# A change to a kernel

A Trainium2 kernel in raw Bass for eight cores. Each change is traced through the code before it is run; then its result is given, and at the end why.

## The inputs

The reference program's inputs, by name, type and shape, before any split over the cores:

~~~text
x: float32 [8, 112, 512]
ctx_2048: float32 [8, 375, 512]
mask_Bx1xSxS2_ff0: float32 [8, 1, 112, 375]
L0_xattn_ln1_scale: float32 [512]
L0_xattn_ln1_offset: float32 [512]
L0_xattn_wq1: float32 [512, 2048]
L0_xattn_bq1: float32 [2048]
L0_xattn_wk1: float32 [512, 2048]
L0_xattn_bk1: float32 [2048]
L0_xattn_wv1: float32 [512, 2048]
L0_xattn_bv1: float32 [2048]
L0_xattn_wo1: float32 [2048, 512]
L0_xattn_bo1: float32 [512]
L0_xattn_bias_k1: float32 [1, 1, 16, 128]
L0_xattn_bias_v1: float32 [1, 1, 16, 128]
L0_xattn_ln2_scale: float32 [512]
L0_xattn_ln2_offset: float32 [512]
L0_xattn_wq2: float32 [512, 2048]
L0_xattn_bq2: float32 [2048]
L0_xattn_wk2: float32 [512, 2048]
L0_xattn_bk2: float32 [2048]
L0_xattn_wv2: float32 [512, 2048]
L0_xattn_bv2: float32 [2048]
L0_xattn_wo2: float32 [2048, 512]
L0_xattn_bo2: float32 [512]
L0_xattn_bias_k2: float32 [1, 1, 16, 128]
L0_xattn_bias_v2: float32 [1, 1, 16, 128]
L0_xattn_ln_mlp_scale: float32 [512]
L0_xattn_ln_mlp_offset: float32 [512]
L0_xattn_w_fc1: float32 [512, 2048]
L0_xattn_b_fc1: float32 [2048]
L0_xattn_w_fc2: float32 [2048, 512]
L0_xattn_b_fc2: float32 [512]
L1_xattn_Wq: float32 [512, 512]
L1_xattn_bq: float32 [512]
L1_xattn_Wk: float32 [512, 128]
L1_xattn_bk: float32 [128]
L1_xattn_Wv: float32 [512, 128]
L1_xattn_bv: float32 [128]
L1_xattn_Wo: float32 [512, 512]
L1_xattn_bo: float32 [512]
L1_xattn_gamma: float32 [512]
L1_xattn_beta: float32 [512]
~~~

## The kernel

This version passes the check below. Parts that the changes do not touch are left out, as marked.

~~~python
from contextlib import ExitStack
import numpy as np
import concourse.bass as bass
from concourse import mybir
from concourse.alu_op_type import AluOpType as ALU
F32 = mybir.dt.float32
F32R = mybir.dt.float32r
ACT = mybir.ActivationFunctionType
AX = mybir.AxisListType
CORES = 8
P = 128
S, D = 112, 512
T = 375
T1 = T + 1
C = D // P
LAYERS = 2
H, HD = 16, 128
HG = 4
G = H // HG
GROUPS = LAYERS * G
TILES = [(0, 128), (128, 128), (256, T1 - 256)]
NT = len(TILES)
F = 2048
MG = F // D
KV, HS = 8, 16
J = 4
PAIRS = KV // 2
ORDER = [2 * p + a for a in range(2) for p in range(PAIRS)]
PICK = HS + PAIRS * P
# ... lines 30 to 34 left out
PASSES = ((0, 0), (0, 1), (1, 0))
RAW = 3
KT = 6
PR = 4
PS = 3
TB = 4
P_BK, P_BV, P_BIASK = (i * LAYERS * H for i in range(3))
# ... lines 42 to 46 left out
BODY_BLOCKS = [
    [("Q", 1), ("O", 0), ("V", 1)],
    [("K", 2), ("Q", 2), ("O", 1), ("V", 2)],
    [("K", 3), ("Q", 3), ("O", 2), ("V", 3)],
    [("K", 4), ("O", 3), ("V", 4), ("Q", 4), ("K", 5)],
    [("Q", 5), ("O", 4), ("V", 5)],
    [("K", 6), ("Q", 6), ("O", 5), ("V", 6)],
    [("K", 7), ("Q", 7), ("O", 6), ("V", 7)],
    [("K1", 0), ("O", 7), ("A", 0), ("A", 1)],
]
FIRST_BLOCKS = [("K", 0), ("Q", 0), ("V", 0), ("K", 1)]
LAST_BLOCKS = [("A", 2), ("A", 3), ("B", 0), ("B", 1), ("B", 2), ("B", 3), ("LQ", 0), ("LO", 0)]
BLOCKS = FIRST_BLOCKS + sum(BODY_BLOCKS, []) + LAST_BLOCKS
BLOCK = {name: b for b, name in enumerate(BLOCKS)}
# ... lines 61 to 70 stand in the diff
    n = NT * k + t
    return n if n < PT_TILES else (n - PT_TILES) % J * NT + (n - PT_TILES) // J
def pt_free(k, t):
    return max(0, (NT * k + t - PT_TILES) // J + 1)
def low_count(name, chunk):
    if name in POOL_BLOCKS:
        return "w_lo_pool", 4 * POOL_BLOCKS.index(name) + chunk + 1
    return "w_lo", 4 * DVE_BLOCKS.index(name) + chunk + 1
def slot_of(name):
    return LAST_SLOT.get(name, SLOT.get(name[0]))
def projections():
    order = [("K", 0, h) for h in range(HG)] + [("Q", 0, 0)] + [("V", 0, i) for i in range(NT)]
    for w in range(GROUPS):
        n = w + 1
        keys = [("K", n, h) for h in range(HG)]
# ... lines 86 to 92 stand in the diff
            order += keys + [("V", n, 0), ("V", n, 1), ("Q", n, 0), ("V", n, 2)]
        else:
            order += keys[:2] + [("Q", n, 0)] + keys[2:]
    return order + [("F", m, 0) for m in range(MG)] + [("Q1", 0, 0)]
NUMBER = {name: n for n, name in enumerate(projections())}
def release(name):
    kind, w = name
    if kind == "K":
        return ("proj_mm", NUMBER["K", w - 1, HG - 1] + 1) if w else None
    if kind == "Q":
        return ("proj_mm", NUMBER["Q", w - 1, 0] + 1) if w else None
    if kind == "V":
        return ("proj_mm", NUMBER["V", w - 1, NT - 1] + 1) if w else None
    if kind == "O":
# ... lines 107 to 114 left out
def build(nc, x_d, ctx_d, mask_d, w_d, wv_d, par_d, pick_d, rows_d, qrow_d, vrow_d, gb_d, out_d):
    st = ExitStack()
    with st:
        def sb(name, shape, dt=F32):
            return st.enter_context(nc.sbuf_tensor(name, shape, dt))
        def sem(name):
            return st.enter_context(nc.semaphore(name))
# ... lines 122 to 126 left out
        bank = [st.enter_context(nc.psum_tensor(f"bank{i}", [P, 512], F32)) for i in range(8)]
        proj, s_ps, t_ps, o_ps, y_ps = bank[0:3], bank[3:5], bank[5], bank[6], bank[7]
# ... lines 129 to 131 left out
        hb_s = sb("hb_s", [P, 2, C, S], F32R)
        ctx_raw = sb("ctx_raw", [P, C * T])
        ctx_in = ctx_raw[:, :].rearrange("p (c t) -> p c t", c=C)
        ctx_s = sb("ctx_s", [P, 2, C, T1], F32R)
# ... lines 136 to 144 left out
        qT_s = sb("qT_s", [P, 2, HG, S], F32R)
        q_sb = sb("q_sb", [S, D])
        q_row = sb("q_row", [S, D])
# ... lines 148 to 152 left out
        pick = sb("pick", [P, PICK], F32R)
        wv_s = sb("wv_s", [P, 2, C * P], F32R)
        v_wide = sb("v_wide", [P, NT, KV, 2 * HS])
# ... lines 156 to 168 left out
        wv_raw = p_all[:, PR * PW:PR * PW + C * P]
        pick_raw = p_all[:, PR * PW + C * P:PR * PW + C * P + PICK]
        kT_flat = kT_s[:, :, :, :].rearrange("p s l t -> p (s l t)")
        kh_all = kT_flat[:, 0:PAIRS * T1].rearrange("p (c t) -> p c t", c=PAIRS)
        qh_all = kT_flat[:, PAIRS * T1:PAIRS * (T1 + J * S)].rearrange("p (c j q) -> p c j q", c=PAIRS, j=J)
        g_s = v_s[:, :, :, :].rearrange("p l i n -> p (l i n)")[:, 0:4 * HG * S].rearrange(
            "p (s l f q) -> p s l f q", s=2, l=2, f=HG)
        f_sb = ctx_raw[0:S, 0:2 * D].rearrange("p (s n) -> p s n", s=2)
        g32 = [wide, hT]
        raw_flat = w_raw[:, :, :].rearrange("p s n -> p (s n)")
        pT1 = [raw_flat[:, i * J * S:(i + 1) * J * S] for i in range(PT_TILES - NT)] + [
            ctx_raw[:, i * J * S:(i + 1) * J * S] for i in range(NT)]
        z_sb = hT
        rz_wide = q_sb[:, :].rearrange("s (j k d) -> s j k d", j=J, k=KV)
# ... lines 183 to 189 stand in the diff
            sem(n) for n in ("x_loaded", "par_loaded", "out_stored", "rows_loaded", "q_row_loaded"))
        ctx_loaded = [sem(f"ctx_loaded{c}") for c in range(C)]
        first_loaded = [sem(f"first_loaded{c}") for c in range(C)]
        w_loaded = [sem(f"w_loaded{i}") for i in range(RAW)]
# ... lines 194 to 199 stand in the diff
        (w_hi, ctx_hi, k_hi, v_hi, exp_done, pt_hi, o_hi, q_hi, ht_act, hb_hi, wv_hi, pick_out, k1_hi, gelu_done,
         o_part, qh_act, exp1, pt1_act, z_out) = (
            sem(n) for n in ("w_hi", "ctx_hi", "k_hi", "v_hi", "exp_done", "pt_hi", "o_hi", "q_hi", "ht_act", "hb_hi",
                             "wv_hi", "pick_out", "k1_hi", "gelu_done", "o_part", "qh_act", "exp1", "pt1_act", "z_out"))
        (w_lo, ctx_lo, proj_out, max_done, z_inv, p_norm, pt_lo, o_add, o_lo, q_lo, y_add, ln_step, hn_out, ht_dve,
         hb_lo, wv_lo, g_hi, g_lo, max1_done, pt1_dve, z1_inv, z_wide, o_norm, fin, k1_lo, qh_dve, half_stats) = (
            sem(n) for n in ("w_lo", "ctx_lo", "proj_out", "max_done", "z_inv", "p_norm", "pt_lo", "o_add", "o_lo",                              "q_lo", "y_add", "ln_step", "hn_out", "ht_dve", "hb_lo", "wv_lo", "g_hi", "g_lo", "max1_done",
                             "pt1_dve", "z1_inv", "z_wide", "o_norm", "fin",
                             "k1_lo", "qh_dve", "half_stats"))
        consts, pool_step, kbias, k_col, root, bo_add, pads, w_lo_pool = (
            sem(n) for n in ("consts", "pool_step", "kbias", "k_col", "root", "bo_add", "pads", "w_lo_pool"))
        by_name = {"proj_mm": proj_mm, "y_mm": y_mm, "fc2_mm": fc2_mm, "w_lo": w_lo, "w_lo_pool": w_lo_pool}
        def wait_low(eng, name, chunk=3):
            s, count = low_count(name, chunk)
            eng.wait_ge(by_name[s], count)
        def weight_parts(name, chunk):
            b, cols = BLOCK[name], slice(chunk * D, (chunk + 1) * D)
            return w_split[:, slot_of(name), 0, cols], w_split[:, slot_of(name), 1, cols], w_raw[:, b % RAW, cols]
        def weights(name, lo):
            return w_split[:, slot_of(name), lo, :].rearrange("p (c n) -> p c n", c=4)
        block = st.enter_context(nc.Block())
        @block.sync
        def _(sp):
            w_first = w_d[0].rearrange("p (c n) -> p c n", c=4)
            for c in range(C):
                sp.dma_start(ctx_in[:, c, :], ctx_d[:, c, :]).then_inc(ctx_loaded[c], 16)
                sp.dma_start(w_raw[:, 0, c * D:(c + 1) * D], w_first[:, c, :]).then_inc(first_loaded[c], 16)
# ... lines 227 to 231 left out
            def load_query_row(w):
                if w:
                    sp.wait_ge(proj_out, NUMBER["Q", w - 1, 0] + 1)
                sp.dma_start(q_row[:, :], qrow_d[w:w + 1, :].partition_broadcast(S)).then_inc(q_row_loaded, 16)
            def load(b):
# ... lines 237 to 239 left out
                wait_low(sp, BLOCKS[b - RAW])
# ... lines 241 to 254 left out
            for half in range(2):
                cols = slice(half * D // 2, (half + 1) * D // 2)
                sp.wait_ge(fin, half + 2)
                sp.dma_start(out_d[:, cols], x_sb[:, cols]).then_inc(out_stored, 16)
            sp.wait_ge(out_stored, 32)
        @block.gpsimd
        def _(pool):
            pool.memset(ident[:, :], 0.0).then_inc(pool_step, 1)
            pool.memset(f32(ctx_s[:, :, :, 0:1]), 0.0).then_inc(consts, 1)
# ... lines 264 to 281 left out
            def add_bias_row(i):
                if i == 0:
                    pool.wait_ge(rows_loaded, 16)
                if i < 3:
                    pool.wait_ge(hn_out, i + 1)
                else:
                    pool.wait_ge(ht_mm, 5)
                pool.tensor_tensor(x_sb[:, :], x_sb[:, :], bo[:, i, :], ALU.add).then_inc(bo_add, 1)
# ... lines 290 to 299 stand in the diff
            pool.wait_ge(vbias_loaded, 16)
            pool.tensor_tensor(vbias_in[:, 0, :], vbias_in[:, 0, :], vbias_in[:, 1, :], ALU.subtract).then_inc(pool_step, 1)
            split(("V", 0))
            pool.wait_ge(pool_step, 2)
            pool.tensor_copy(vbias_s[:, 0, :], vbias_in[:, 0, :]).then_inc(pool_step, 1)
            pool.wait_ge(pool_step, 3)
            pool.tensor_tensor(vbias_s[:, 1, :], vbias_in[:, 0, :], f32(vbias_s[:, 0, :]), ALU.subtract).then_inc(pool_step, 1)
            pool.wait_ge(pool_step, 4)
            pool.memset(p_sb[:, 0:PR, T1:PW], 0.0).then_inc(pads, 1)
            add_bias_row(0)
            for w in range(GROUPS):
# ... lines 311 to 317 stand in the diff
                    pool.wait_ge(pick_out, 1)
                    pool.memset(p_sb[:, PR:PS * J, T:PW], 0.0).then_inc(pads, 1)
                    pool.memset(v_wide[:, :, :, :], 0.0).then_inc(pads, 1)
                if w < GROUPS - 1:
                    key_columns(w + 1)
                if w % G == G - 1:
                    inverse_root(w // G + 1)
                    add_bias_row(w // G + 1)
            split(("A", 2))
# ... lines 327 to 333 stand in the diff
        @block.scalar
        def _(act):
            def split(b, c):
                name = BLOCKS[b]
                if b == 0:
                    act.wait_ge(first_loaded[c], 16)
                elif c == 0:
                    act.wait_ge(w_loaded[b % RAW], loads(b))
                    if release(name):
                        s, count = release(name)
                        act.wait_ge(by_name[s], count)
                hi, _, full = weight_parts(name, c)
                act.activation(hi, full, ACT.Copy).then_inc(w_hi, 1)
            def key_hi(w, h):
                n = HG * w + h
                act.wait_ge(proj_mm, NUMBER["K", w, h] + 1)
# ... lines 350 to 352 left out
            def value_hi(w, i):
                rows = TILES[i][1]
                act.wait_ge(proj_mm, NUMBER["V", w, i] + 1)
                after(act, pv_mm, HG * w)
                act.activation(v_s[0:rows, 0, i, :], proj[NUMBER["V", w, i] % 3][0:rows, :], ACT.Copy).then_inc(v_hi, 1)
            def exps(w, h):
                n = HG * w + h
                if n == 0:
                    act.wait_ge(pads, 1)
                act.wait_ge(max_done, n + 1)
                after(act, t_mm, n - PR + 1)
                act.activation(p_sb[:, n % PR, 0:T1], s_ps[n % 2][0:S, 0:T1], ACT.Exp, bias=nmax[:, n % PR:n % PR + 1],
                               accum_out=zsum[:, n % PR:n % PR + 1]).then_inc(exp_done, 1)
            def probs_hi(w, h):
# ... lines 367 to 369 left out
                act.activation(pT_s[:, n % 2, 0, :], t_ps[:, 0:NT * S], ACT.Copy).then_inc(pt_hi, 1)
# ... lines 371 to 376 left out
            def heads_hi(w, pair):
                hs = slice(2 * pair, 2 * pair + 2)
                act.wait_ge(o_add, 2 * w + pair + 1)
                after(act, y_mm, w)
                act.activation(oT_s[:, 0, hs], wide[:, hs, :], ACT.Copy).then_inc(o_hi, 1)
# ... lines 382 to 385 left out
            def input_hi(times):
# ... lines 387 to 390 left out
                for c in range(2):
                    act.activation(hT[:, c, :], t_ps[:, c * S:(c + 1) * S], ACT.Identity, scale=par[:, at + c:at + c + 1],
                                   bias=par[:, at + C + c:at + C + c + 1]).then_inc(ht_act, 1)
                act.wait_ge(ht_act, 2 * (times + 1))
                act.activation(hb_s[:, 0, 0:2, :], hT[:, 0:2, :], ACT.Copy).then_inc(hb_hi, 1)
                act.wait_ge(ht_dve, 2 * (times + 1))
                act.activation(hb_s[:, 0, 2:4, :], hT[:, 2:4, :], ACT.Copy).then_inc(hb_hi, 1)
# ... lines 398 to 409 left out
                def some(first, end):
                    for k in range(first, end):
                        split(base + k // 4, k % 4)
# ... lines 413 to 497 left out
            def keys1_hi(c):
                n = NUMBER["K1", 0, c]
                act.wait_ge(proj_mm, n + 1)
                if c == 0:
                    act.wait_ge(s_mm, HG * GROUPS)
                act.activation(kh_all[:, c, 1:T1], proj[n % 3][:, 1:T1], ACT.Identity,
                               bias=par[:, P_BK1 + c:P_BK1 + c + 1]).then_inc(k1_hi, 1)
            def split_all(name, part=range(4)):
                for c in part:
                    split(BLOCK[name], c)
            def gelus(m):
                act.wait_ge(gt_mm, m + 1)
                after(act, g_lo, m - 1)
                for f in range(HG):
                    act.activation(g32[m % 2][:, f, :], (t_ps, o_ps)[m % 2][:, f * S:(f + 1) * S], ACT.Gelu,
                                   bias=par[:, P_FC1 + HG * m + f:P_FC1 + HG * m + f + 1]).then_inc(gelu_done, 1)
            for c in range(C):
                act.wait_ge(ctx_loaded[c], 16)
                act.activation(ctx_s[:, 0, c, 1:T1], ctx_in[:, c, :], ACT.Copy).then_inc(ctx_hi, 1)
# ... lines 517 to 558 left out
            some(12, 16)
            load_table(0, ACT.Gelu)
            keys1_hi(2)
            split_all(("A", 2))
            input_hi(LAYERS)
# ... lines 564 to 571 stand in the diff
            split_all(("B", 3))
            gelus(3)
            load_table(1, ACT.Exp)
            split_all(("LQ", 0))
            split_all(("LO", 0))
            for half in range(2):
                act.wait_ge(ht_mm, 4 + half)
                act.activation(hb_s[:, 0, 2 * half:2 * half + 2, :], q1_ps[half][:, 0:2 * S].rearrange("p (c q) -> p c q", c=2),
                               ACT.Copy).then_inc(hb_hi, 1)
            for half in range(2):
# ... lines 582 to 591 stand in the diff
                    i = k % PS * J + j
                    act.activation(p_sb[:, i, 0:T], p_sb[:, i, 0:T], ACT.Exp, bias=nmax1[:, i:i + 1], scale=-1.0,
                                   accum_out=zsum1[:, j, ORDER[k]:ORDER[k] + 1]).then_inc(exp1, 1)
            def probs1_out(k, t):
                if (k, t) in PT_ACT:
# ... lines 597 to 605 stand in the diff
            for k in range(KV):
                probs1_out(k, 0)
                if k + 2 < KV:
                    exps1(k + 2, range(0, 3))
                probs1_out(k, 1)
                if k + 2 < KV:
                    exps1(k + 2, range(3, J))
                probs1_out(k, 2)
            act.wait_ge(z_mm, 1)
            act.activation(z_sb[:, :, :], s_ps[0][:, 0:J * S].rearrange("p (j q) -> p j q", j=J), ACT.Copy).then_inc(z_out, 1)
            for half in range(2):
                js = slice(2 * half, 2 * half + 2)
                act.wait_ge(o_norm, half + 1)
                act.activation(oT_s[:, 0, js], wide[:, js, :], ACT.Identity, bias=par[:, P_BV1:P_BV1 + 1]).then_inc(o_hi, 1)
        @block.tensor
        def _(pe):
            done = [0]
            def product(out, pairs, part=None, weight=None):
                for i in part or range(len(pairs)):
                    l, r = pairs[i]
                    if weight:
                        wait_low(pe, weight, i)
                    for k, (a, b) in enumerate(PASSES):
                        mm = pe.matmul(out, l(a), r(b), start=(i == 0 and k == 0),
                                       stop=(i == len(pairs) - 1 and k == len(PASSES) - 1))
                return mm
            def projection(name, rows, cols, pairs, part=None, weight=None):
# ... lines 633 to 636 left out
                mm = product(proj[n % 3][0:rows, 0:cols], pairs, part, weight)
                if part is None or len(pairs) - 1 in part:
                    mm.then_inc(proj_mm, 1)
# ... lines 640 to 644 left out
            def values(w, i, part=None):
                first, rows = TILES[i]
# ... lines 647 to 649 left out
            def from_input(name, block_name, times, part=range(C)):
                for c in part:
                    if c % 2 == 0:
                        pe.wait_ge(hb_lo, 2 * times - 1 + c // 2)
                    projection(name, S, D, [(lambda l, c=c: hb_s[:, l, c, :], lambda l, c=c: weights(block_name, l)[:, c, :])
                                            for c in range(C)], range(c, c + 1), block_name)
            def queries(w, part=range(C)):
                from_input(("Q", w, 0), ("Q", w), w // G + 1, part)
            def queries_turn(w, name):
                pe.wait_ge(proj_out, NUMBER[name] + 1)
                after(pe, pt_lo, HG * w)
                for h in range(HG):
                    mm = pe.transpose(t_ps[:, h * S:(h + 1) * S], q_sb[:, h * P:(h + 1) * P], ident[0:S, 0:S])
                mm.then_inc(qt_mm, 1)
            def scores(w, h):
                n = HG * w + h
                if h == 0:
                    pe.wait_ge(q_lo, w + 1)
                pe.wait_ge(proj_out, NUMBER["K", w, h] + 1)
                pe.wait_ge(k_col, n + 1)
                after(pe, exp_done, n - 1)
                product(s_ps[n % 2][0:S, 0:T1], [(lambda l: qT_s[:, l, h, :], lambda l: kT_s[:, n % KT, l, :])]).then_inc(s_mm, 1)
            def probs_turn(w, h):
# ... lines 673 to 675 left out
                for t in range(NT):
                    mm = pe.transpose(t_ps[:, t * S:(t + 1) * S], p_sb[:, n % PR, t * P:(t + 1) * P], ident[0:S, 0:S])
                mm.then_inc(t_mm, 1)
            def head_out(w, h):
# ... lines 680 to 687 left out
                out, first = pv_ps[h // 2], h % 2 * 2 * S
                for t, (_, r) in enumerate(TILES):
# ... lines 690 to 692 left out
                    mm = pe.matmul(out[:, first:first + S], v_parts[1], pT_s[0:r, n % 2, 0, t * S:(t + 1) * S],
                                   start=False, stop=(t == NT - 1))
                mm.then_inc(pv_mm, 1)
            def project(w, name, part=range(HG)):
                for h in part:
# ... lines 698 to 701 left out
                    mm = product(y_ps[0:S, :], [(lambda l, h=h: oT_s[:, l, h, :], lambda l, h=h: weights(name, l)[:, h, :])
# ... lines 703 to 705 left out
            def turn_input(times, src):
                for c in range(C):
                    mm = pe.transpose((t_ps, y_ps)[c // 2][:, c % 2 * S:(c % 2 + 1) * S], src[:, c * P:(c + 1) * P],
# ... lines 709 to 761 left out
            def body_last(w):
# ... lines 763 to 781 left out
                project(w, ("O", w))
# ... lines 783 to 786 left out
                queries(w + 1)
                values(w + 1, 2, range(0, 3))
                queries_turn(w + 1, ("Q", w + 1, 0))
                values(w + 1, 2, range(3, 4))
            def keys1(c, part=None):
# ... lines 792 to 811 stand in the diff
                pe.wait_ge(proj_out, NUMBER["F", m, 0] + 1)
                after(pe, gelu_done, HG * (m - 1))
                for f in range(HG):
                    mm = pe.transpose((t_ps, o_ps)[m % 2][:, f * S:(f + 1) * S], f_sb[:, m % 2, f * P:(f + 1) * P], ident[0:S, 0:S])
                mm.then_inc(gt_mm, 1)
            def fc2_part(m, f, half):
                cols = slice(half * D // 2, (half + 1) * D // 2)
                for k, (a, b) in enumerate(PASSES):
                    mm = pe.matmul(f2_ps[half][0:S, 0:D // 2], g_s[:, m % 2, a, f, :], weights(("B", m), b)[:, f, cols],
                                   start=(m == 0 and f == 0 and k == 0), stop=(m == MG - 1 and f == HG - 1 and k == 2))
                return mm
            def fc2(m):
                pe.wait_ge(g_lo, m + 1)
                if m < MG - 1:
                    for f in range(HG):
                        wait_low(pe, ("B", m), f)
                        for half in range(2):
                            mm = fc2_part(m, f, half)
                    mm.then_inc(fc2_mm, 1)
                else:
                    for half in range(2):
                        for f in range(HG):
                            wait_low(pe, ("B", m), f)
                            mm = fc2_part(m, f, half)
                        mm.then_inc(fc2_mm, 1)
            pe.wait_ge(consts, 3)
            for c in range(C):
                for k, (a, b) in enumerate(PASSES):
# ... lines 840 to 846 left out
                    for h in range(3):
                        mm = pe.matmul(proj[h][:, 0:T1], weights(("K", 0), a)[:, c, h * P:(h + 1) * P], ctx_s[:, b, c, :],
                                       start=(c + k == 0), stop=(c == C - 1 and k == 2))
                        if c == C - 1 and k == 2:
                            mm.then_inc(proj_mm, 1)
# ... lines 852 to 879 left out
            head_out(w, 2)
            head_out(w, 3)
            keys1(1, range(1, 4))
            project(w, ("O", w))
# ... lines 884 to 895 stand in the diff
            fc2(0)
            fc1_turn(3)
# ... lines 898 to 934 stand in the diff
            def turned_out(k, t):
                if (k, t) in PT_ACT:
                    pe.wait_ge(pt1_act, PT_ACT.index((k, t)) + 1)
                else:
                    pe.wait_ge(pt1_dve, PT_DVE.index((k, t)) + 1)
            def probs1_turn(k, t):
                n = NT * k + t
                if t == 0:
                    pe.wait_ge(exp1, J * (k + 1))
# ... lines 944 to 957 stand in the diff
                for c in range(PAIRS):
                    k = PAIRS * half + c
# ... lines 960 to 973 stand in the diff
                for j in range(J):
                    if k + 2 < KV:
                        scores1(k + 2, j)
                    if j < NT:
                        probs1_turn(k, j)
                    if k == PAIRS + 1 and j == 1:
                        heads1_out(0, 1)
                if k in (PAIRS, PAIRS + 1):
                    heads1_out(0, 2 * (k - PAIRS))
            pe.wait_ge(z_wide, 1)
            for j in range(J):
                mm = pe.transpose(s_ps[0][:, j * S:(j + 1) * S], q_sb[:, j * P:(j + 1) * P], ident[0:S, 0:S])
            mm.then_inc(z_mm, 1)
            for t in range(NT):
                heads1_out(1, t)
            for half in range(2):
                cols = slice(half * D // 2, (half + 1) * D // 2)
                for h in range(HG):
                    if half == 0 and h % 2 == 0:
                        pe.wait_ge(o_lo, 2 * GROUPS + h // 2 + 1)
                    if half == 0 and h == 0:
                        pe.wait_ge(max1_done, J * KV)
                    for l, r in PASSES:
                        if half == 0 and r:
                            wait_low(pe, ("LO", 0), h)
                        mm = pe.matmul(y1_ps[half][0:S, 0:D // 2], oT_s[:, l, h, :], weights(("LO", 0), r)[:, h, cols],
                                       start=(h == 0 and l + r == 0), stop=(h == HG - 1 and l == 1))
                mm.then_inc(y_mm, 1)
        @block.vector
        def _(dve):
# ... lines 1004 to 1006 left out
            def split(b, c):
                if BLOCKS[b] in DVE_BLOCKS:
                    hi, lo, full = weight_parts(BLOCKS[b], c)
                    low(hi, lo, full, w_hi, 4 * b + c + 1, w_lo)
            def key_lo(w, h):
                n = HG * w + h
                dve.wait_ge(k_hi, n + 1)
                dve.scalar_tensor_tensor(kT_s[:, n % KT, 1, 1:T1], proj[NUMBER["K", w, h] % 3][:, 1:T1],
                                         par[:, P_BK + n:P_BK + n + 1], f32(kT_s[:, n % KT, 0, 1:T1]),
                                         ALU.add, ALU.subtract).then_inc(proj_out, 1)
            def value_lo(w, i):
                rows = TILES[i][1]
                low(v_s[0:rows, 0, i, :], v_s[0:rows, 1, i, :], proj[NUMBER["V", w, i] % 3][0:rows, :], v_hi, NT * w + i + 1, proj_out)
            def row_max(w, h):
                n = HG * w + h
                dve.wait_ge(s_mm, n + 1)
                dve.tensor_reduce(nmax[:, n % PR:n % PR + 1], s_ps[n % 2][0:S, 0:T1], AX.X, ALU.max, negate=True).then_inc(max_done, 1)
            def normalise(w, h):
                n = HG * w + h
                dve.wait_ge(exp_done, n + 1)
                dve.reciprocal(rz[:, n % PR:n % PR + 1], zsum[:, n % PR:n % PR + 1]).then_inc(z_inv, 1)
                dve.wait_ge(z_inv, n + 1)
                dve.tensor_scalar(p_sb[:, n % PR, 0:T1], p_sb[:, n % PR, 0:T1], rz[:, n % PR:n % PR + 1], None,
                                  ALU.mult).then_inc(p_norm, 1)
# ... lines 1031 to 1033 left out
            def heads_add(w, pair):
                dve.wait_ge(o_part, 2 * w + pair + 1)
                for h in range(2 * pair, 2 * pair + 2):
                    first, bias = h % 2 * 2 * S, P_BV + HG * w + h
                    ins = dve.scalar_tensor_tensor(wide[:, h, :], pv_ps[pair][:, first:first + S], par[:, bias:bias + 1],
                                                   wide[:, h, :], ALU.add, ALU.add)
                ins.then_inc(o_add, 1)
# ... lines 1041 to 1097 left out
                def some(first, end):
                    for k in range(first, end):
                        split(base + k // 4, k % 4)
                return some
            def split_all(name, part=range(4)):
                for c in part:
                    split(BLOCK[name], c)
# ... lines 1105 to 1208 left out
            def keys1_lo(c):
                n = NUMBER["K1", 0, c]
                dve.wait_ge(k1_hi, c + 1)
                for a in range(2):
                    rows = slice((4 * a + 2) * HS, 4 * (a + 1) * HS)
# ... lines 1214 to 1228 stand in the diff
                dve.tensor_copy(f_sb[:, m % 2, :], proj[NUMBER["F", m, 0] % 3][0:S, :]).then_inc(proj_out, 1)
            def gelu_parts(m):
                after(dve, fc2_mm, m - 1)
                dve.wait_ge(gelu_done, HG * (m + 1))
                dve.tensor_copy(g_s[:, m % 2, 0], g32[m % 2][:, :, :]).then_inc(g_hi, 1)
                low(g_s[:, m % 2, 0], g_s[:, m % 2, 1], g32[m % 2][:, :, :], g_hi, m + 1, g_lo)
            dve.wait_ge(consts, 2)
            for c in range(C):
                low(ctx_s[:, 0, c, 1:T1], ctx_s[:, 1, c, 1:T1], ctx_in[:, c, :], ctx_hi, c + 1, ctx_lo)
                split(0, c)
# ... lines 1239 to 1287 left out
            heads_lo(w, 1)
            keys1_lo(0)
            keys1_lo(1)
            add_out(w, y_mm, w + 1)
            row_stats(LAYERS, EPS0)
# ... lines 1293 to 1309 stand in the diff
            gelu_parts(2)
            split_all(("B", 3))
            gelu_parts(3)
            for half in range(2):
                cols = slice(half * D // 2, (half + 1) * D // 2)
                dve.wait_ge(fc2_mm, MG + half)
                if half == 0:
                    dve.wait_ge(bo_add, 3)
                    dve.wait_ge(y_add, GROUPS)
                dve.tensor_tensor(x_sb[:, cols], x_sb[:, cols], f2_ps[half][0:S, 0:D // 2], ALU.add).then_inc(y_add, 1)
            for half in range(2):
                cs = slice(2 * half, 2 * half + 2)
# ... lines 1322 to 1340 stand in the diff
                    dve.wait_ge(pads, 4)
                after(dve, t1_mm, NT * (k - PS + 1))
                for j in js:
                    i = k % PS * J + j
                    n = J * k + j
                    dve.wait_ge(s1_mm, n + 1)
                    dve.tensor_tensor_reduce(p_sb[:, i, 0:T], s1_ps[n % 3][0:S, 1:T1], mask_sb[:, :], -1.0, 3.4e38,
                                             ALU.add, ALU.min, nmax1[:, i:i + 1]).then_inc(max1_done, 1)
            def probs1_out(k, t):
                if (k, t) in PT_DVE:
# ... lines 1351 to 1360 stand in the diff
                if k == KV - 1:
                    dve.wait_ge(exp1, J * KV)
                    dve.reciprocal(zsum1[:, :, :], zsum1[:, :, :]).then_inc(z1_inv, 1)
                    dve.wait_ge(z1_inv, 1)
                    dve.tensor_copy(rz_wide, zsum1[:, :, :].unsqueeze(3).broadcast_to([S, J, KV, HS])).then_inc(z_wide, 1)
# ... lines 1366 to 1369 left out
                if k + 2 < KV:
                    masked(k + 2, range(2, J))
                probs1_out(k, 2)
            dve.wait_ge(z_out, 1)
            dve.wait_ge(pv1_mm, 2 * NT)
            for half in range(2):
                js = slice(2 * half, 2 * half + 2)
                dve.tensor_tensor(wide[:, js, :], o_ps[:, 2 * half * S:2 * (half + 1) * S].rearrange("p (j q) -> p j q", j=2),
                                  z_sb[:, js, :], ALU.mult).then_inc(o_norm, 1)
            for half in range(2):
                js = slice(2 * half, 2 * half + 2)
                dve.wait_ge(o_hi, 2 * GROUPS + half + 1)
                dve.scalar_tensor_tensor(oT_s[:, 1, js], wide[:, js, :], par[:, P_BV1:P_BV1 + 1], f32(oT_s[:, 0, js]),
                                         ALU.add, ALU.subtract).then_inc(o_lo, 1)
            for half in range(2):
                cols = slice(half * D // 2, (half + 1) * D // 2)
                dve.wait_ge(y_mm, GROUPS + half + 1)
                if half == 0:
                    dve.wait_ge(bo_add, 4)
                    dve.wait_ge(y_add, GROUPS + 2)
                dve.tensor_tensor(x_sb[:, cols], x_sb[:, cols], y1_ps[half][0:S, 0:D // 2], ALU.add).then_inc(y_add, 1)
                dve.wait_ge(y_add, GROUPS + half + 3)
                dve.bn_stats(stats_halves[:, half, :], x_sb[:, cols]).then_inc(half_stats, 1)
# ... lines 1393 to 1396 left out
            dve.tensor_scalar(rstd[:, 0:1], mv[:, 1:2], EPS1, None, ALU.add).then_inc(ln_step, 1)
# ... lines 1398 to 1401 left out
            for half in range(2):
                cols = slice(half * D // 2, (half + 1) * D // 2)
                dve.scalar_tensor_tensor(x_sb[:, cols], x_sb[:, cols], rstd[:, 1:2], gb[:, 1, cols], ALU.mult, ALU.add).then_inc(fin, 1)
def lay_out(a):
# ... lines 1406 to 1431 left out
    pick = np.zeros((PAIRS, 2, HS, PICK), np.float32)
# ... lines 1433 to 1461 left out
~~~

## The check

Each version is built for the chip and then run in the instruction-level simulator with its race detector on. The run must end, and the outputs must be finite and agree with the reference within bounds. A version can fail by a data race, a semaphore race, a deadlock, NaN or inf, wrong values, a read of memory that it has not written, or a refusal by the build. The simulator fills memory that was never written with NaN and refuses most reads of bytes that still belong to an earlier tile.

## Change 1, to the kernel above

~~~diff
--- before.py
+++ after.py
@@ -61,10 +61,13 @@
 SLOT = {"K": 0, "Q": 1, "O": 2, "V": 3}
 LAST_SLOT = {("K1", 0): 0, ("A", 0): 1, ("A", 1): 3, ("A", 2): 2, ("A", 3): 0, ("B", 0): 1, ("B", 1): 3, ("B", 2): 2, ("B", 3): 0,
              ("LQ", 0): 1, ("LO", 0): 3}
-POOL_BLOCKS = [name for name in BLOCKS if name in (("V", 0), ("A", 2), ("B", 1), ("LQ", 0), ("LO", 0)) or name[0] == "O"
+POOL_BLOCKS = [name for name in BLOCKS if name in (("V", 0), ("A", 2), ("LQ", 0), ("LO", 0)) or name[0] == "O"
                or name[0] == "Q" and name[1] % G]
 DVE_BLOCKS = [name for name in BLOCKS if name not in POOL_BLOCKS]
 PT_TILES = 16
+PICKED = [(0, 0), (1, 0), (0, 1), (1, 1), (2, 0), (2, 1), (3, 0), (3, 1)]
+QH_ACT = [(0, 0), (1, 0), (1, 1), (3, 0), (3, 1)]
+QH_DVE = [(0, 1), (2, 0), (2, 1)]
 PT_ACT = [(k, t) for k in range(KV) for t in range(NT) if t == 0 or t == 2 and k % 4 == 3]
 PT_DVE = [(k, t) for k in range(KV) for t in range(NT) if (k, t) not in PT_ACT]
 def pt_tile(k, t):
@@ -86,7 +89,7 @@
         if w % G:
             order += [("V", w, i) for i in range(NT)]
         if w == GROUPS - 1:
-            order += [("K1", 0, c) for c in range(PAIRS)] + [("V1", 0, 0)]
+            order += [("K1", 0, c) for c in range(PAIRS)]
         elif w % G == 0:
             order += keys[:3] + [("Q", n, 0)] + keys[3:]
         elif w % G == G - 1:
@@ -183,7 +186,9 @@
         pv_ps = (o_ps, y_ps)
         f2_ps = (y_ps, s_ps[0])
         q1_ps = (t_ps, y_ps)
+        q1_out = (proj[NUMBER["Q1", 0, 0] % 3], proj[(NUMBER["Q1", 0, 0] + 1) % 3])
         y1_ps = (y_ps, s_ps[1])
+        v1_ps = (s_ps[1][:, 0:P], o_ps[:, 0:P], o_ps[:, P:2 * P])
         s1_ps = (s_ps[0], s_ps[1], y_ps)
         t1_ps = (proj[0], proj[1], proj[2], t_ps)
         x_loaded, par_loaded, out_stored, rows_loaded, q_row_loaded = (
@@ -194,6 +199,7 @@
         vbias_loaded, wv_loaded, pick_loaded, mask_loaded, gb_loaded = (
             sem(n) for n in ("vbias_loaded", "wv_loaded", "pick_loaded", "mask_loaded", "gb_loaded"))
         v_row = sem("v_row")
+        v1_mm, v1_out = sem("v1_mm"), sem("v1_out")
         proj_mm, qt_mm, s_mm, t_mm, pv_mm, y_mm, ht_mm, gt_mm, fc2_mm, pick_mm, s1_mm, t1_mm, pv1_mm, z_mm = (
             sem(n) for n in ("proj_mm", "qt_mm", "s_mm", "t_mm", "pv_mm", "y_mm", "ht_mm", "gt_mm", "fc2_mm", "pick_mm",
                              "s1_mm", "t1_mm", "pv1_mm", "z_mm"))
@@ -290,10 +296,12 @@
             def value_row(w):
                 pool.wait_ge(proj_out, NUMBER["V", w, 0] + 1)
                 pool.dma_start(f32(v_s[0:1, :, 0, :]), f32(vbias_s[w:w + 1, :, :])).then_inc(v_row, 16)
-            def split(name):
+            def split(name, behind={}):
                 for c in range(4):
                     hi, lo, full = weight_parts(name, c)
                     pool.wait_ge(w_hi, 4 * BLOCK[name] + c + 1)
+                    if c in behind:
+                        pool.wait_ge(p_norm, behind[c])
                     pool.tensor_tensor(lo, full, f32(hi), ALU.subtract).then_inc(w_lo_pool, 1)
             inverse_root(0)
             key_columns(0)
@@ -311,7 +319,7 @@
                 value_row(w)
                 for name in BODY_BLOCKS[w]:
                     if name in POOL_BLOCKS:
-                        split(name)
+                        split(name, {1: HG * w + 2, 3: HG * w + 4} if w == GROUPS - 1 else {})
                 if w == 0:
                     pool.wait_ge(wv_hi, 1)
                     pool.wait_ge(wv_lo, 1)
@@ -327,7 +335,8 @@
             pool.wait_ge(t_mm, HG * GROUPS)
             pool.memset(p_sb[:, 0:PR, T:T1], 0.0).then_inc(pads, 1)
             pool.memset(f32(kh_all[:, :, 0:1]), 0.0).then_inc(pads, 1)
-            for name in (("B", 1), ("LQ", 0), ("LO", 0)):
+            pool.wait_ge(g_lo, MG)
+            for name in (("LQ", 0), ("LO", 0)):
                 split(name)
             add_bias_row(3)
             inverse_root(3)
@@ -564,8 +573,8 @@
             keys1_hi(3)
             split_all(("A", 3))
             split_all(("B", 0))
+            gelus(0)
             split_all(("B", 1))
-            gelus(0)
             gelus(1)
             split_all(("B", 2))
             gelus(2)
@@ -582,10 +591,11 @@
                 act.wait_ge(qt_mm, GROUPS + half + 1)
                 act.activation(qT_s[:, 0, 2 * half:2 * half + 2, :], q1_ps[half][:, 0:2 * S].rearrange("p (j q) -> p j q", j=2),
                                ACT.Copy, scale=SCALE1).then_inc(q_hi, 1)
-            def picked_out(c):
-                act.wait_ge(pick_mm, c + 1)
-                act.activation(qh_all[:, c], t1_ps[c][:, 0:J * S].rearrange("p (j q) -> p j q", j=J), ACT.Copy
-                               ).then_inc(qh_act, 1)
+            def picked_out(c, half):
+                js = slice(2 * half, 2 * half + 2)
+                act.wait_ge(pick_mm, PICKED.index((c, half)) + 1)
+                act.activation(qh_all[:, c, js], t1_ps[c][:, 2 * half * S:2 * (half + 1) * S].rearrange("p (j q) -> p j q", j=2),
+                               ACT.Copy).then_inc(qh_act, 1)
             def exps1(k, js):
                 for j in js:
                     act.wait_ge(max1_done, J * k + j + 1)
@@ -597,9 +607,12 @@
                     act.wait_ge(t1_mm, NT * k + t + 1)
                     after(act, pv1_mm, pt_free(k, t))
                     act.activation(pT1[pt_tile(k, t)], t1_ps[(NT * k + t) % TB][:, 0:J * S], ACT.Copy).then_inc(pt1_act, 1)
-            picked_out(0)
-            picked_out(2)
+            picked_out(0, 0)
+            picked_out(1, 0)
+            picked_out(1, 1)
             exps1(0, range(J))
+            picked_out(3, 0)
+            picked_out(3, 1)
             exps1(1, range(J))
             for name in BLOCKS[-RAW:]:
                 wait_low(act, name)
@@ -792,20 +805,16 @@
                 wk = lambda l, i: weights(("K1", 0), l)[:, i, c * P:(c + 1) * P]
                 projection(("K1", 0, c), P, T1, [(lambda l, i=i: wk(l, i), lambda l, i=i: ctx_s[:, l, i, :]) for i in range(C)],
                            part, ("K1", 0) if c == 0 else None)
-            def values1(tiles):
-                n = NUMBER["V1", 0, 0]
-                if 0 in tiles:
-                    assert n == done[0]
-                    pe.wait_ge(proj_out, n - 2)
+            def values1(t, part=range(C)):
+                rows = P if t < NT - 1 else T - (NT - 1) * P
+                if t == 0 and 0 in part:
                     pe.wait_ge(wv_lo, 1)
-                for t in tiles:
-                    rows = P if t < NT - 1 else T - (NT - 1) * P
-                    mm = product(proj[n % 3][0:rows, t * P:(t + 1) * P], [
-                        (lambda l, c=c: ctx_s[:, l, c, 1 + t * P:1 + t * P + rows],
-                         lambda l, c=c: wv_s[:, l, c * P:(c + 1) * P]) for c in range(C)])
-                if NT - 1 in tiles:
-                    mm.then_inc(proj_mm, 1)
-                    done[0] += 1
+                    pe.wait_ge(exp_done, HG * GROUPS)
+                mm = product(v1_ps[t][0:rows, :], [
+                    (lambda l, c=c: ctx_s[:, l, c, 1 + t * P:1 + t * P + rows],
+                     lambda l, c=c: wv_s[:, l, c * P:(c + 1) * P]) for c in range(C)], part)
+                if C - 1 in part:
+                    mm.then_inc(v1_mm, 1)
             def fc1(m, part=range(C)):
                 from_input(("F", m, 0), ("A", m), LAYERS + 1, part)
             def fc1_turn(m):
@@ -884,12 +893,11 @@
             keys1(2)
             keys1(3)
             turn_normed(LAYERS)
-            values1(range(0, 2))
-            values1(range(2, 3))
+            values1(0)
             fc1(0)
             fc1(1)
+            fc1_turn(0)
             fc1(2)
-            fc1_turn(0)
             fc1_turn(1)
             fc1(3)
             fc1_turn(2)
@@ -898,37 +906,56 @@
             fc2(1)
             fc2(2)
             fc2(3)
-            for half in range(2):
+            def turn_x(half):
                 pe.wait_ge(y_add, GROUPS + half + 1)
                 for c in range(2 * half, 2 * half + 2):
                     mm = pe.transpose(q1_ps[half][:, c % 2 * S:(c % 2 + 1) * S], x_sb[:, c * P:(c + 1) * P], ident[0:S, 0:S])
                 mm.then_inc(ht_mm, 1)
-            from_input(("Q1", 0, 0), ("LQ", 0), LAYERS + 2)
-            for half in range(2):
+            def queries1(half):
+                cols = slice(half * D // 2, (half + 1) * D // 2)
+                for c in range(C):
+                    if half == 0:
+                        if c == 0:
+                            pe.wait_ge(proj_out, NUMBER["Q1", 0, 0])
+                        if c % 2 == 0:
+                            pe.wait_ge(hb_lo, 2 * (LAYERS + 1) + c // 2 + 1)
+                        wait_low(pe, ("LQ", 0), c)
+                    for k, (a, b) in enumerate(PASSES):
+                        mm = pe.matmul(q1_out[half][0:S, 0:D // 2], hb_s[:, a, c, :], weights(("LQ", 0), b)[:, c, cols],
+                                       start=(c + k == 0), stop=(c == C - 1 and k == 2))
+                mm.then_inc(proj_mm, 1)
+            def queries1_turn(half):
                 pe.wait_ge(proj_out, NUMBER["Q1", 0, 0] + half + 1)
                 for j in range(2 * half, 2 * half + 2):
                     mm = pe.transpose(q1_ps[half][:, j % 2 * S:(j % 2 + 1) * S], q_sb[:, j * P:(j + 1) * P], ident[0:S, 0:S])
                 mm.then_inc(qt_mm, 1)
-            def pick_pair(c):
-                pe.wait_ge(q_lo, GROUPS + 2)
-                if c == 0:
+            def pick_pair(c, half):
+                pe.wait_ge(q_lo, GROUPS + half + 1)
+                if c == 0 and half == 0:
                     pe.wait_ge(pick_out, 1)
-                    pe.wait_ge(proj_out, NUMBER["V1", 0, 0] + 1)
+                if half == 0:
+                    pe.wait_ge(proj_out, NUMBER["Q1", 0, 0] + 2)
                 for l in range(2):
                     first = c * P + HS * (1 - l)
-                    mm = pe.matmul(t1_ps[c][:, 0:J * S], pick[:, first:first + P],
-                                   qT_s[:, l, :, :].rearrange("p j q -> p (j q)"), start=(l == 0), stop=(l == 1))
+                    mm = pe.matmul(t1_ps[c][:, 2 * half * S:2 * (half + 1) * S], pick[:, first:first + P],
+                                   qT_s[:, l, 2 * half:2 * half + 2, :].rearrange("p j q -> p (j q)"),
+                                   start=(l == 0), stop=(l == 1))
                 mm.then_inc(pick_mm, 1)
-            def picked(c):
-                pe.wait_ge((qh_act, qh_dve)[c % 2], c // 2 + 1)
+            def picked(c, half):
+                if (c, half) in QH_ACT:
+                    pe.wait_ge(qh_act, QH_ACT.index((c, half)) + 1)
+                else:
+                    pe.wait_ge(qh_dve, QH_DVE.index((c, half)) + 1)
             def scores1(k, j):
                 c, rows = ORDER[k] // 2, slice(ORDER[k] % 2 * 4 * HS, (ORDER[k] % 2 + 1) * 4 * HS)
                 n = J * k + j
-                if j == 0:
-                    picked(c)
+                if j % 2 == 0:
+                    picked(c, j // 2)
                 if n == 0:
                     pe.wait_ge(proj_out, NUMBER["K1", 0, PAIRS - 1] + 1)
                     pe.wait_ge(pads, 5)
+                if n == 1:
+                    pe.wait_ge(v1_out, 1)
                 after(pe, max1_done, n - 2)
                 pe.matmul(s1_ps[n % 3][0:S, 0:T1], qh_all[rows, c, j, :], kh_all[rows, c, :],
                           start=True, stop=True).then_inc(s1_mm, 1)
@@ -944,14 +971,15 @@
                 if n >= TB:
                     turned_out((n - TB) // NT, (n - TB) % NT)
                 else:
-                    picked(n)
+                    picked(n, 0)
+                    picked(n, 1)
                 for j in range(J):
                     mm = pe.transpose(t1_ps[n % TB][:, j * S:(j + 1) * S], p_sb[:, k % PS * J + j, t * P:(t + 1) * P],
                                       ident[0:S, 0:S])
                 mm.then_inc(t1_mm, 1)
             def heads1_out(half, t):
                 if half == 0 and t == 0:
-                    pe.wait_ge(o_add, 2 * GROUPS)
+                    pe.wait_ge(v1_out, NT)
                 for k in range(PAIRS * half, PAIRS * (half + 1)):
                     turned_out(k, t)
                 rows = P if t < NT - 1 else T - (NT - 1) * P
@@ -960,14 +988,28 @@
                     mm = pe.matmul(o_ps[2 * HS * c:2 * HS * (c + 1), 0:J * S], v_wide[0:rows, t, ORDER[k], :],
                                    pT1[pt_tile(k, t)][0:rows, :], start=(half == 0 and t == 0), stop=(half == 1 and t == NT - 1))
                 mm.then_inc(pv1_mm, 1)
-            pick_pair(0)
-            pick_pair(1)
+            turn_x(0)
+            values1(1, range(0, 2))
+            turn_x(1)
+            values1(1, range(2, 4))
+            queries1(0)
+            queries1(1)
+            queries1_turn(0)
+            values1(2, range(0, 2))
+            queries1_turn(1)
+            pick_pair(0, 0)
+            pick_pair(1, 0)
+            values1(2, range(2, 4))
+            pick_pair(0, 1)
             scores1(0, 0)
             scores1(0, 1)
-            pick_pair(2)
+            pick_pair(1, 1)
             scores1(0, 2)
             scores1(0, 3)
-            pick_pair(3)
+            for half in range(2):
+                pick_pair(2, half)
+            for half in range(2):
+                pick_pair(3, half)
             for j in range(J):
                 scores1(1, j)
             for k in range(KV):
@@ -1214,15 +1256,15 @@
                     dve.scalar_tensor_tensor(kh_all[rows, c, 1:T1], proj[n % 3][rows, 1:T1], par[rows, P_BK1 + c:P_BK1 + c + 1],
                                              f32(kh_all[rows, c, 1:T1]), ALU.add, ALU.subtract
                                              ).then_inc((k1_lo, proj_out)[a], 1)
-            def values1_out():
-                dve.wait_ge(pads, 3)
-                dve.wait_ge(proj_mm, NUMBER["V1", 0, 0] + 1)
-                for t in range(NT):
-                    rows = P if t < NT - 1 else T - (NT - 1) * P
-                    for a in range(2):
-                        src = proj[NUMBER["V1", 0, 0] % 3][0:rows, t * P:(t + 1) * P].rearrange("p (c n) -> p c n", c=PAIRS)
-                        ins = dve.tensor_copy(v_wide[0:rows, t, a::2, a * HS:(a + 1) * HS], src[:, :, a * HS:(a + 1) * HS])
-                ins.then_inc(proj_out, 1)
+            def values1_out(t):
+                if t == 0:
+                    dve.wait_ge(pads, 3)
+                dve.wait_ge(v1_mm, t + 1)
+                rows = P if t < NT - 1 else T - (NT - 1) * P
+                src = v1_ps[t][0:rows, :].rearrange("p (c n) -> p c n", c=PAIRS)
+                for a in range(2):
+                    ins = dve.tensor_copy(v_wide[0:rows, t, a::2, a * HS:(a + 1) * HS], src[:, :, a * HS:(a + 1) * HS])
+                ins.then_inc(v1_out, 1)
             def fc1_out(m):
                 dve.wait_ge(proj_mm, NUMBER["F", m, 0] + 1)
                 after(dve, gt_mm, m - 1)
@@ -1293,17 +1335,18 @@
             some(12, 13)
             inverse_deviation(LAYERS)
             normed(LAYERS)
-            some(13, 16)
             keys1_lo(2)
             input_lo(LAYERS)
+            some(13, 16)
             keys1_lo(3)
-            values1_out()
+            values1_out(0)
             fc1_out(0)
             split_all(("A", 3))
             fc1_out(1)
             split_all(("B", 0))
+            gelu_parts(0)
             fc1_out(2)
-            gelu_parts(0)
+            split_all(("B", 1))
             gelu_parts(1)
             fc1_out(3)
             split_all(("B", 2))
@@ -1322,19 +1365,21 @@
                 low(hb_s[:, 0, cs, :], hb_s[:, 1, cs, :], (t_ps, y_ps)[half][:, 0:2 * S].rearrange("p (c q) -> p c q", c=2),
                     hb_hi, 2 * (LAYERS + 1) + half + 1, hb_lo)
             n = NUMBER["Q1", 0, 0]
-            dve.wait_ge(proj_mm, n + 1)
             dve.wait_ge(q_row_loaded, 16 * (GROUPS + 1))
             for half in range(2):
                 cols = slice(half * D // 2, (half + 1) * D // 2)
-                dve.tensor_tensor(q_sb[:, cols], proj[n % 3][0:S, cols], q_row[:, cols], ALU.add).then_inc(proj_out, 1)
+                dve.wait_ge(proj_mm, n + half + 1)
+                dve.tensor_tensor(q_sb[:, cols], q1_out[half][0:S, 0:D // 2], q_row[:, cols], ALU.add).then_inc(proj_out, 1)
             for half in range(2):
                 js = slice(2 * half, 2 * half + 2)
                 dve.wait_ge(q_hi, GROUPS + half + 1)
                 dve.scalar_tensor_tensor(qT_s[:, 1, js, :], q1_ps[half][:, 0:2 * S].rearrange("p (j q) -> p j q", j=2), SCALE1,
                                          f32(qT_s[:, 0, js, :]), ALU.mult, ALU.subtract).then_inc(q_lo, 1)
-            def picked_out(c):
-                dve.wait_ge(pick_mm, c + 1)
-                dve.tensor_copy(qh_all[:, c], t1_ps[c][:, 0:J * S].rearrange("p (j q) -> p j q", j=J)).then_inc(qh_dve, 1)
+            def picked_out(c, half):
+                js = slice(2 * half, 2 * half + 2)
+                dve.wait_ge(pick_mm, PICKED.index((c, half)) + 1)
+                dve.tensor_copy(qh_all[:, c, js], t1_ps[c][:, 2 * half * S:2 * (half + 1) * S].rearrange("p (j q) -> p j q", j=2)
+                                ).then_inc(qh_dve, 1)
             def masked(k, js):
                 if k == 0:
                     dve.wait_ge(mask_loaded, 16)
@@ -1351,10 +1396,13 @@
                     dve.wait_ge(t1_mm, NT * k + t + 1)
                     after(dve, pv1_mm, pt_free(k, t))
                     dve.tensor_copy(pT1[pt_tile(k, t)], t1_ps[(NT * k + t) % TB][:, 0:J * S]).then_inc(pt1_dve, 1)
-            picked_out(1)
+            picked_out(0, 1)
             masked(0, range(J))
-            picked_out(3)
+            picked_out(2, 0)
+            picked_out(2, 1)
             masked(1, range(J))
+            values1_out(1)
+            values1_out(2)
             for name in BLOCKS[-RAW:]:
                 wait_low(dve, name)
             for k in range(KV):
~~~

### Trace

1. Hunks in order.
   - POOL_BLOCKS loses B1. PICKED, QH_ACT and QH_DVE are new.
   - `projections()` drops V1. New names are q1_out (proj banks), v1_ps (bank 4 and two parts of bank 6), v1_mm and v1_out.
   - Pool `split` can wait on p_norm. Pool waits on g_lo before LQ and LO.
   - ACT runs gelus(0) before B1, and its picked_out is now per half.
   - PE: values1 is per tile, fc1_turn(0) is earlier, and turn_x, queries1, pick_pair and picked are per half. scores1 and heads1_out get new v1_out waits, and the startup sequence is rewritten.
   - DVE: values1_out is per tile, input_lo and gelu_parts(0) move, B1 is added, q_sb comes from two banks, and picked_out is per half.

2. Do the projection numbers still meet the counts? The first eight are K, Q and V of group 0. After w=0..6 the list holds 13, 21, 29, 40, 45, 53, 61 entries. At w=7 three V entries give 64. K1 is 64..67, F is 68..71 and Q1 is 72. K1 adds one proj_out per pair through `(k1_lo, proj_out)[a]`, and each fc1_out adds one, so proj_out is 72 after F3. queries1(0) waits for exactly 72. q1_out is proj[0] and proj[1], last used by F1 and F2, whose copies lie inside those 72. The two halves raise proj_mm to 73 and 74, and DVE waits `n + half + 1`, also 73 and 74. The counts agree.

3. Do the weight counts follow the new owner of B1? DVE order at the end is A1, A3, B0, B1, B2, B3. DVE_BLOCKS lists them in the same order. Pool order is O7, A2, LQ, LO, as in POOL_BLOCKS. Both match `low_count`.

4. Can the new Pool waits form a cycle? For w=7, O7 chunk 1 waits p_norm 30 and chunk 3 waits 32. `normalise(7, h)` gives 29+h, from scores and exp_done. The project of O7 comes after head_out(w, 3) in the printed PE order, so probabilities do not wait on O7 there. The middle of body_last is left out and is not judged. `pool.wait_ge(g_lo, MG)` needs B0..B3 only, all DVE blocks now; their raw loads wait for A1, A2, A3 and B0, none of them LQ or LO. The pads increments stand before that wait. Nothing printed closes a loop.

5. Does the fc1 and gelu reorder block? PE runs fc1(0), fc1(1), fc1_turn(0). The turn needs proj_out 69 from fc1_out(0). ACT has split A3 and B0 before gelus(0), and DVE has done B0 before gelu_parts(0). F2 needs proj_out 68 and F3 needs 69 by the three-bank rotation, both already given (the wait itself is in left-out lines). B1 on ACT follows gelus(0), and B1 on DVE follows fc1_out(2), which needs A2 from Pool. Pool reaches A2 without g_lo. Every step has a producer ahead of it.

6. values1(0) writes bank 4. `exp_done, HG * GROUPS` means exp 31, the last reader of s_ps[1], is finished. DVE copies the tile and raises v1_out to 1; scores1(0,1), the next writer of that bank, waits for it. This is ordered.

7. values1(1) and values1(2) share bank 6. Does the second `start` damage the first group? Tile 1 finishes (parts 0-1, then 2-3) before tile 2 starts, and the PSUM page says the bits are cleared, not the data. Does DVE read bank 6 while PE writes tile 2? v1_mm 2 alone would allow it. But values1_out(1) stands behind masked(1, ...), whose last wait is s1_mm 8, and those scores come after values1(2) on PE. Matmuls complete in program order by the TensorE page, so the read is late enough. Earlier gelus(3) reads of bank 6 are closed by fc2(3)'s g_lo 4. heads1_out waits v1_out 3.

8. turn_x and queries1. turn_x(0) writes bank 5 after y_add 9, and turn_x(1) writes bank 7 after y_add 10, which frees f2_ps[0]. queries1 waits hb_lo 7 and 8, so the readers of banks 5 and 7 are done before queries1_turn rewrites them. Both halves lie in separate banks throughout.

9. Order of the pick counts. PE issues (0,0), (1,0), (0,1), (1,1), (2,0), (2,1), (3,0), (3,1), which equals PICKED. ACT copies (0,0), (1,0), (1,1), (3,0), (3,1), which is QH_ACT. DVE copies (0,1), (2,0), (2,1), which is QH_DVE. No index is wrong, and scores1(0,2) asks for `picked(0, 1)`, i.e. qh_dve 1.

10. Are the pick halves in separate banks like the other halves? `t1_ps[c][:, 2 * half * S:2 * (half + 1) * S]` puts half 0 of c=0 in columns 0..223 and half 1 in columns 224..447 of proj[0]. It is one bank, over all 128 partitions. ACT's picked_out(0,0) starts at pick_mm 1. PE's pick_pair(0,1) waits q_lo 10, and `proj_out` only for half 0. q_lo 10 depends on ACT's q_hi copies, which stand before picked_out(0,0) on ACT, so it says nothing about that read. PE does (1,0) and part of values1(2) between, which takes time but is not a wait. So the PE write to bank 0 is unordered against the ACT read of bank 0.

11. The same question for the other pairs.
   - c=1: pick_pair(1,1) follows scores1(0,0) (qh_act 1) and scores1(0,1) (v1_out 1). ACT's (1,0) read needs qh_act 2 to be known finished, and nothing waits for that.
   - c=2: `for half in range(2): pick_pair(2, half)` runs back to back. DVE reads (2,0) from pick_mm 5 while PE may be writing (2,1) in the same bank. DVE comes to it after masked(0, 3), released by s1_mm 4, which PE issues just before these picks, so overlap is near.
   - c=3 on bank 5 has the same form with ACT.
   - On bank 0, DVE reads (0,1) at pick_mm 3 with no wait on ACT's (0,0) read.

12. Does disjoint addressing save it? The Trainium skill's PSUM page says two engines on one bank and quadrant collide even on different columns, reads against reads included, and that guards go by bank and quadrant, not by address. In the old code a single pick_mm per c followed the whole bank, and one engine copied it. The later probs1_turn waits picked(n, 0) and picked(n, 1), so only the picks themselves are exposed.

13. Weighing. Counts, slots, accumulation groups and waits elsewhere close. The unordered same-bank accesses in the pick phase stay open; bytes do not overlap, so a detector working only on bytes would let the version pass with right values. With bank conflicts counted, the expected first failure is a race on a proj bank between pick_pair and picked_out, most plainly for c=2.

Verdict before the run: it fails with a data race (chance of passing: 40 in 100).

### Result

The version failed with a data race.

~~~text
PsumBankConflict: PSUM bank conflict (core 0): PE WRITE(bank0) and the earlier Activation READ(bank0) both use PSUM bank 0, partitions 0-31, and nothing orders them: the earlier instruction is Activation instruction #377 and engine PE is only synchronized with Activation instructions through #376.
Prior Instruction I-1230 : ACT Activation wait:S[pick_mm]>=1 out=[dt.float32r@kT_s_set+1504:[[4512, 128], [1, 224]]] in=[dt.float32@bank0_set:[[512, 128], [1, 224]], 0, 1, 0] func=ActivationFunctionType.Copy  update:S[qh_act]++1
Current Instruction I-3483 :  PE Matmult wait:S[q_lo]>=10 out=[dt.float32@bank0_set+224:[[512, 128], [1, 224]]] in=[dt.float32r@qT_s_set+224:[[896, 128], [1, 224]], dt.float32r@pick_set+16:[[528, 128], [1, 128]]] start_tensor_calc=True stop_tensor_calc=False tile_size=(128, 128) tile_position=(0, 0) 
~~~

## Trying a fix

Step 10 found this: PE instruction I-3483, pick_pair(0,1) after q_lo 10, against ACT instruction #377 (I-1230), picked_out(0,0) after pick_mm 1, in bank0. PE knows ACT only through #376. Step 11's pairs share it. Each second pick must wait for picked(c, 0), which also orders both readers.

~~~diff
--- before.py
+++ after.py
@@ -936,4 +936,6 @@
                 if half == 0:
                     pe.wait_ge(proj_out, NUMBER["Q1", 0, 0] + 2)
+                else:
+                    picked(c, 0)
                 for l in range(2):
                     first = c * P + HS * (1 - l)
~~~

The second picks now wait for qh_act 1, qh_act 2, qh_dve 2 and qh_act 4. The last two copies stand behind masked(0) and exps1(0), which need only s1_mm 4, already issued by PE, so no cycle forms. A half-1 reader follows pick_mm and hence the half-0 copy. Bank 6 is ordered by s1_mm 8 and v1_out 3. The remaining risk is a later conflict hidden by this first message, in a part not yet reached; that weighs little. Chance of passing: 88 in 100.

The patched version passed the check.

The run confirms that the added waits close the reported conflict and open no deadlock in the simulator; it was not run on a chip. The patch cures the fault and gives up each second pick's overlap with the first half's copy. "must wait" is too strong: a separate bank would also do. "need only s1_mm 4" is false: `exps1(0, range(J))` waits for max1_done up to 4, and `masked(0, range(J))` for mask_loaded too.

## Why change 1 failed

The deciding rule, from the Trainium skill's PSUM page, goes by bank and quadrant, not by bytes. Before the change, one pick_mm followed all 448 columns of a pick and one engine read them, so nothing wrote that bank during the read.

A chip would be exposed too: by that page a PE write beside another engine's read there raises an error and mostly spoils the read. An overlap in time is possible, not certain; not run.

The trace in hindsight. The forecast was right, by the right cause. Step 10 decided it, and step 12 supplied the rule. Step 8 is loose in "y_add 10, which frees f2_ps[0]": count 9 already frees f2_ps[0], and 10, which comes after it, frees f2_ps[1], which is s_ps[0]; bank 7 is safe. Step 4 is too narrow in "needs B0..B3 only": g_lo 4 also needs the A blocks through fc1, A2 from Pool among them, but Pool splits A2 before that wait. Step 13 is off in "most plainly for c=2": the reported pair is c=0. The result settles its doubt about a detector working only on bytes, since bank conflicts are counted. The exposures of step 11 at c=1, 2 and 3, and ACT beside DVE on bank 0, follow from the printed waits but no run named them; the patched version orders them all. Step 4 left body_last unjudged, and step 5's rotation waits rest on left-out lines.

To carry over. When a PSUM result is split into halves with separate counts, check that the second half's write and the other engine's read of the first half are ordered, either the write behind the read or the read behind the write, or that the second half lies in another bank or in other quadrants, and that two engines reading halves in one bank and quadrant are ordered too; disjoint columns do not help.
